# A change to a kernel

A Trainium2 kernel in raw Bass. Each change is traced through the code before it is run; then its result is given, and at the end why.

## The inputs

From the reference program:

~~~python
kernel_name = 'mk_flamingo_gated_d1_seqx_r8_c1d5ba'
~~~

The reference program's inputs, by name, type and shape:

~~~text
x: float32 [16, 128, 128]
ctx_768: float32 [16, 77, 96]
g_xattn: float32 [1]
g_ffn: float32 [1]
L0_xattn_Wq: float32 [128, 128]
L0_xattn_bq: float32 [128]
L0_xattn_Wkv: float32 [256, 96]
L0_xattn_bkv: float32 [256]
L0_xattn_Wo: float32 [128, 128]
L0_xattn_bo: float32 [128]
L0_ffn_Wg: float32 [4, 128, 4]
L0_ffn_bg: float32 [4, 4]
L0_ffn_W1: float32 [4, 128, 512]
L0_ffn_b1: float32 [4, 512]
L0_ffn_W2: float32 [4, 512, 128]
L0_ffn_b2: float32 [4, 128]
~~~

## The kernel

This version passes the check below. Parts that the changes do not touch are left out, as marked.

~~~python
from contextlib import ExitStack
import concourse.bass as bass
from concourse import mybir
P = 128
F32 = mybir.dt.float32
F32R = mybir.dt.float32r
BF16 = mybir.dt.bfloat16
ALU = mybir.AluOpType
ACT = mybir.ActivationFunctionType
AX = mybir.AxisListType
EPS = 1e-5
def flamingo_gated_block(
# ... lines 13 to 30 left out
):
    B, L, D = x.shape
    M, C = ctx_in.shape[1:]
    ROUNDS, _, E = Wg.shape
    F = W1.shape[2]
    H = 16
    DH = D // H
    SCALE = float(DH) ** -0.5
    HQ = 32 // DH
    NQ = P // 32
    N = B * L
    CH = 512
    NC = N // CH
    TC = CH // P
    NF = F // P
    STEPS = ROUNDS * NC
    HM = HQ * M
    PAIRS = STEPS // 2
    TP = 2 * TC
# ... lines 50 to 53 left out
    KC = 3
    RP = -(-HM // KC)
    rows_of = [min(RP, HM - RP * c) for c in range(KC)]
# ... lines 57 to 62 left out
    with ExitStack() as stack:
        def sb(name, shape, dt=F32):
            return stack.enter_context(nc.sbuf_tensor(name, shape, dt))
        def sem(name):
            return stack.enter_context(nc.semaphore(name))
        ps = stack.enter_context(nc.psum_tensor("ps", [P, 8, CH], F32))
        ident = sb("ident", [P, P])
        head_at = sb("head_at", [P, NQ, HQ])
        head_mask = sb("head_mask", [P, HQ])
        row_head = sb("row_head", [P, KC, HQ, DH])
        before = sb("before", [P, E, E])
        after = sb("after", [P, E, E])
        minus_half = sb("minus_half", [P, B])
        gates = sb("gates", [P, 2])
        tgates = sb("tgates", [P, 2])
        NCOL = E * NF + E + 3
        rows_in = sb("rows_in", [NCOL, P])
# ... lines 80 to 88 stand in the diff
        bg_row = sb("bg_row", [P, ROUNDS * E])
        wq_in = sb("wq_in", [P, D])
        wk_in = sb("wk_in", [P, C])
        wv_in = sb("wv_in", [P, C])
        wo_in = sb("wo_in", [P, D])
        wT = sb("wT", [P, 4, P])
# ... lines 95 to 99 left out
        w2_lo = sb("w2_lo", [P, E * NF * D], F32R)
        x_sb = sb("x_sb", [P, B, D])
        x1_sb = x_sb
        stats = sb("stats", [P, B, 6])
        mv = sb("mv", [P, B, 2])
        veps = sb("veps", [P, B])
# ... lines 106 to 113 stand in the diff
        cur = sb("cur", [P, N])
        x_lo = sb("x_lo", [P, NC, CH], F32R)
        x_hi = sb("x_hi", [P, NC, CH], F32R)
        lga = sb("lga", [P, TP, E])
# ... lines 118 to 127 left out
        cwT = sb("cwT", [TP * E, P])
        cwb_even = sb("cwb_even", [P, 2, E, CH])
        attention = ExitStack()
        def early(name, shape, dt=F32):
            return attention.enter_context(nc.sbuf_tensor(name, shape, dt))
        w1_in = early("w1_in", [P, E * F])
        w2_in = early("w2_in", [P, E * NF * D])
        ctx_sb = early("ctx_sb", [M, B, C])
        ctxT = early("ctxT", [C, B, 2, M])
        xnT = early("xnT", [P, 2, CH])
        kT = early("kT", [P, B * M])
        q_hi = early("q_hi", [P, 2, CH], F32R)
        q_lo = early("q_lo", [P, 2, CH], F32R)
# ... lines 141 to 147 stand in the diff
        contrib = sb("contrib", [P, 2, CH])
        g_sb = sb("g_sb", [P, NF, CH])
        h_hi = sb("h_hi", [P, 2, NF, CH], F32R)
        h_lo = sb("h_lo", [P, 2, NF, CH], F32R)
# ... lines 152 to 163 left out
        c_ready = sem("c_ready")
        headmask_ready = sem("headmask_ready")
        tg_ready = sem("tg_ready")
        fill_done = sem("fill_done")
# ... lines 168 to 174 left out
        bo_gated = sem("bo_gated")
        xadd_done = sem("xadd_done")
        job_mm = sem("job_mm")
        job_act = sem("job_act")
        job_dve = sem("job_dve")
        q_hi_done = sem("q_hi_done")
        k_stage = sem("k_stage")
# ... lines 182 to 192 stand in the diff
        wg_split = sem("wg_split")
        xt_done = sem("xt_done")
        cur_ready = sem("cur_ready")
        x_hi_done = sem("x_hi_done")
# ... lines 197 to 215 left out
        SC = 0
# ... lines 217 to 219 left out
        def acc(b):
            return ps[:, 6 + b % 2, :]
# ... lines 222 to 224 left out
        def job(key, reader, bank):
            jobs[key] = (len(jobs), reader, len(readers[reader]) + 1, bank, last_on.get(bank))
            readers[reader].append(key)
            last_on[bank] = key
        job("W", "act", 0)
        job("COLS", "act", 1)
        job(("CTX", 0), "act", 2)
        job(("K", 0), "act", 3)
# ... lines 233 to 253 stand in the diff
            job(key, reader, TB + turn[0] % 2)
            turn[0] += 1
        for b in range(B):
            first, second = between(b)
            next_job(("PT", b, 0), "act")
            for key, reader in first:
                next_job(key, reader)
            next_job(("PT", b, 1), "act")
# ... lines 262 to 267 stand in the diff
                eng.wait_ge(job_act, n)
            elif reader == "dve":
                eng.wait_ge(job_dve, n)
            elif reader == "router":
                eng.wait_ge(gate_step, 2)
            else:
                eng.wait_ge(cwT_moved, 1)
        def written(eng, key):
# ... lines 276 to 282 stand in the diff
            return bank(("CWT", 0))[0:TP * E, 0:P] if q == 0 else ps[0:TP * E, 7, 0:P]
        WP = E * F // 8
        W_AT = 4
        def router_at(u):
            q = u // (2 * E) + 1
            at = u % (2 * E)
# ... lines 289 to 299 left out
        def _(sp):
# ... lines 301 to 309 left out
            sp.dma_start(gates[:, 0:1], g_xattn.rearrange("(o a) -> o a", o=1).to_broadcast([P, 1])).then_inc(gates_ld, 16)
            sp.dma_start(gates[:, 1:2], g_ffn.rearrange("(o a) -> o a", o=1).to_broadcast([P, 1])).then_inc(gates_ld, 16)
            sp.dma_start(bo_in[:, :], bo.unsqueeze(0).to_broadcast([P, D])).then_inc(small_ld, 16)
            load_x(2)
            load_x(3)
            sp.dma_start(bg_row[:, :], bg.rearrange("r e -> (r e)").unsqueeze(0)
                          .to_broadcast([P, ROUNDS * E])).then_inc(moe_ld, 16)
# ... lines 317 to 321 left out
            def spread_weights(q):
# ... lines 323 to 326 left out
                sp.dma_start(cw_d[q % 2], cwT[:, :]).then_inc(cw_st, 16)
                sp.wait_ge(cw_st, 16 * (q + 1))
                for i in (2 * q, 2 * q + 1):
# ... lines 330 to 332 left out
                    sp.dma_start(cwb[c].rearrange("p e n -> p (e n)"),
                                 cw_d[q % 2].rearrange("(i r) p -> i (r p)", i=2)[i % 2].unsqueeze(0)
                                 .to_broadcast([P, E * CH])).then_inc(cwb_ld[c], 16)
# ... lines 336 to 343 left out
        def _(pool):
# ... lines 345 to 357 left out
            nc.gpsimd.affine_select(out=head_at[:, :, :], in_=head_at[:, :, :], compare_op=ALU.is_ge, fill=0.0,
                                    base=DH - 1, pattern=[[32, NQ], [DH, HQ]],
                                    channel_multiplier=-1).then_inc(c_ready, 1)
# ... lines 361 to 364 left out
            nc.gpsimd.affine_select(out=row_head[:, :, :, :], in_=row_head[:, :, :, :], compare_op=ALU.is_ge,
                                    fill=0.0, base=M - 1, pattern=[[-RP, KC], [M, HQ], [0, DH]],
                                    channel_multiplier=-1).then_inc(c_ready, 1)
            nc.gpsimd.affine_select(out=before[:, :, :], in_=before[:, :, :], compare_op=ALU.is_ge, fill=0.0,
                                    base=-1, pattern=[[1, E], [-1, E]], channel_multiplier=0).then_inc(c_ready, 1)
            nc.gpsimd.affine_select(out=after[:, :, :], in_=after[:, :, :], compare_op=ALU.is_ge, fill=0.0,
                                    base=-1, pattern=[[-1, E], [1, E]], channel_multiplier=0).then_inc(c_ready, 1)
            def rstd_of(norm, c):
                n, tt = LN.index((norm, c)) + 1, slice(TC * c, TC * (c + 1))
                pool.wait_ge(mv_ready, TC * n)
                nc.gpsimd.tensor_scalar(veps[:, tt], mv[:, tt, 1], EPS, None, ALU.add).then_inc(veps_ready, 1)
                pool.wait_ge(veps_ready, n)
                nc.gpsimd.tensor_tensor(rstd[:, tt], veps[:, tt], minus_half[:, tt], ALU.pow).then_inc(rstd_ready, 1)
            def normalise(norm, c):
                pool.wait_ge(rstd_ready, LN.index((norm, c)) + 1)
                if norm == 1:
                    written(pool, ("XN", c))
                for b in range(TC * c, TC * (c + 1)):
                    nc.gpsimd.tensor_scalar(xn[:, b, :], x_sb[:, b, :], mv[:, b, 0:1], rstd[:, b:b + 1],
                                            ALU.subtract, ALU.mult).then_inc(xn_ready, 1)
            headm = head_mask[:, :].unsqueeze(2).to_broadcast([P, HQ, M])
            def stage_k(b):
# ... lines 387 to 393 left out
                nc.gpsimd.tensor_tensor(k_f[:, :, :], kb, headm, ALU.mult).then_inc(k_stage, 1)
                nc.gpsimd.tensor_tensor(k_hi[:, s, :].rearrange("p (h m) -> p h m", m=M), kb, headm,
                                        ALU.mult).then_inc(k_stage, 1)
                pool.wait_ge(k_stage, 3 * b + 2)
                nc.gpsimd.tensor_tensor(k_lo[:, s, :], k_f[:, :, :].rearrange("p h m -> p (h m)"), k_hi[:, s, :].bitcast(F32),
                                        ALU.subtract).then_inc(k_stage, 1)
            def add_bias(b):
# ... lines 401 to 403 left out
                if b % TC == 0 and b > 0:
                    pool.wait_ge(xn_ready, TC * LN.index((0, b // TC)))
                nc.gpsimd.tensor_tensor(x_sb[:, b, :], x_sb[:, b, :], bo_row[:, :], ALU.add).then_inc(xadd_done, 1)
            def split_w(p):
                s = slice(p * WP, (p + 1) * WP)
                pool.wait_ge(w_hi, 2 * p + 2)
                nc.gpsimd.tensor_tensor(w1_lo[:, s], w1_in[:, s], w1_hi[:, s].bitcast(F32),
                                        ALU.subtract).then_inc(w_split, 1)
                nc.gpsimd.tensor_tensor(w2_lo[:, s], w2_in[:, s], w2_hi[:, s].bitcast(F32),
                                        ALU.subtract).then_inc(w_split, 1)
            rstd_of(0, 0)
            rstd_of(0, 1)
            pool.wait_ge(headmask_ready, 1)
            stage_k(0)
            stage_k(1)
            normalise(0, 1)
            pool.wait_ge(small_ld, 16)
# ... lines 421 to 435 stand in the diff
            rstd_of(1, NC - 1)
            normalise(1, NC - 1)
        @block.scalar
        def _(act):
            act.dma_start(rows_in[0:E * NF, :], b1.rearrange("e (k p) -> (e k) p", p=P)).then_inc(rows_ld, 16)
            act.dma_start(rows_in[E * NF:E * NF + E, :], b2).then_inc(rows_ld, 16)
            act.dma_start(rows_in[NCOL - 3:NCOL - 2, :], bq.unsqueeze(0)).then_inc(rows_ld, 16)
            for t in range(2):
                act.dma_start(rows_in[NCOL - 2 + t:NCOL - 1 + t, :].rearrange("o (h d) -> o h d", h=H),
                              bkv_v[t].unsqueeze(0)).then_inc(rows_ld, 16)
            for c in range(NC):
# ... lines 447 to 456 stand in the diff
                nc.scalar.activation(ctxT[:, TC * c:TC * (c + 1), :, :],
                                     bank(("CTX", c))[0:C, 0:TC * M].rearrange("p (b m) -> p b m", b=TC)
                                     .unsqueeze(2).to_broadcast([C, TC, 2, M]), ACT.Copy).then_inc(job_act, 1)
            def move_k(c):
                written(act, ("K", c))
                if c == 0:
                    moved(act, "COLS")
                nc.scalar.activation(kT[:, TC * M * c:TC * M * (c + 1)], bank(("K", c))[:, 0:TC * M],
                                     ACT.Identity, bias=bk_c[:, 0:1]).then_inc(job_act, 1)
            def move_xn(c):
                written(act, ("XN", c))
                if c >= 2:
                    written(act, ("Q", c - 2))
                nc.scalar.activation(xnT[:, c % 2, :], bank(("XN", c)), ACT.Copy).then_inc(job_act, 1)
            def stage_q(c):
                written(act, ("Q", c))
# ... lines 473 to 486 stand in the diff
                    act.wait_ge(pv_done, b)
# ... lines 488 to 493 stand in the diff
                    act.wait_ge(moe_ld, 16 * 4)
                nc.scalar.activation(w1_hi[:, w], w1_in[:, w], ACT.Copy).then_inc(w_hi, 1)
                nc.scalar.activation(w2_hi[:, w], w2_in[:, w], ACT.Copy).then_inc(w_hi, 1)
            def move_cur(c):
                if c < NC - 1:
                    written(act, ("XT", c))
                    nc.scalar.activation(cur[:, CH * c:CH * (c + 1)], bank(("XT", c)), ACT.Copy).then_inc(job_act, 1)
                else:
                    act.wait_ge(xt_done, 1)
                    nc.scalar.activation(cur[:, CH * c:CH * (c + 1)], ps[:, 7, :], ACT.Copy).then_inc(cur_ready, 1)
# ... lines 504 to 506 left out
            def move_cwT(q):
# ... lines 508 to 512 left out
                nc.scalar.activation(cwT[:, :], CWT(q), ACT.Copy).then_inc(cwT_moved, 1)
            move_ctx(0)
            move_k(0)
            move_xn(0)
            stage_q(0)
            act.wait_ge(gates_ld, 32)
# ... lines 519 to 546 stand in the diff
                if u >= 1:
                    act.wait_ge(lo_done, NF * (u - 1) + k + 1)
                e = u % E
                nc.scalar.activation(g_sb[:, k, :], ps[:, k, :], ACT.Gelu_apprx_tanh,
                                     bias=b1_c[:, e * NF + k:e * NF + k + 1]).then_inc(gelu_done, 1)
            def high(u, k):
                act.wait_ge(gelu_done, NF * u + k + 1)
                if u >= 2:
                    act.wait_ge(y_done, u - 1)
                nc.scalar.activation(h_hi[:, u % 2, k, :], g_sb[:, k, :], ACT.Copy).then_inc(hi_done, 1)
            def hidden(u):
                gelu(u, 0)
                gelu(u, 1)
                high(u, 0)
                gelu(u, 2)
                high(u, 1)
# ... lines 563 to 573 stand in the diff
                    gate(q)
                if at_move:
                    move_cwT(q)
        @block.vector
        def _(dve):
            nc.vector.memset(v_st[:, :, :, :, :, :], 0.0).then_inc(fill_done, 1)
            def moments(norm, c):
# ... lines 581 to 585 left out
                    nc.vector.bn_stats(stats[:, b, :], x_sb[:, b, :]).then_inc(bn_step, 1)
                dve.wait_ge(bn_step, TC * (LN.index((norm, c)) + 1))
                for b in range(TC * c, TC * (c + 1)):
# ... lines 589 to 595 stand in the diff
                written(dve, ("V", c, k))
                if c >= 2:
                    dve.wait_ge(pv_done, TC * (c - 1))
                n = rows_of[k]
                nc.vector.tensor_tensor(
                    v_st[0:n, c % 2, k, :, :, DH * k:DH * k + PW].rearrange("p b q w -> p (b q) w"),
# ... lines 602 to 626 stand in the diff
                nc.vector.scalar_tensor_tensor(out=x1_sb[:, b, :], in0=acc(b)[:, 2 * L:2 * L + D],
                                               scalar=tgates[:, 0:1], in1=x_sb[:, b, :],
                                               op0=ALU.mult, op1=ALU.add).then_inc(x1_done, 1)
            def split_x(i):
                c = i % NC
                if i < NC - 1:
                    moved(dve, ("XT", c))
                elif i == NC - 1:
                    dve.wait_ge(cur_ready, 1)
                else:
                    dve.wait_ge(added, E * (i - NC) + E)
                    dve.wait_ge(w1_done, E * NF * (i - NC + 1))
                cc = cur[:, c * CH:(c + 1) * CH]
                nc.vector.tensor_copy(x_hi[:, c, :], cc).then_inc(x_hi_done, 1)
                dve.wait_ge(x_hi_done, i + 1)
                nc.vector.tensor_tensor(x_lo[:, c, :], cc, x_hi[:, c, :].bitcast(F32),
                                        ALU.subtract).then_inc(x_split, 1)
            def low(u, k):
                dve.wait_ge(hi_done, NF * u + k + 1)
                if u >= 2:
                    dve.wait_ge(y_done, u - 1)
                nc.vector.tensor_tensor(h_lo[:, u % 2, k, :], g_sb[:, k, :],
                                        h_hi[:, u % 2, k, :].bitcast(F32), ALU.subtract).then_inc(lo_done, 1)
            def share(u):
# ... lines 651 to 655 left out
                nc.vector.scalar_tensor_tensor(out=contrib[:, u % 2, :], in0=ps[:, YB + u % 2, :],
                                               scalar=b2_c[:, e:e + 1], in1=cwb[i % NC][:, e, :],
                                               op0=ALU.add, op1=ALU.mult).then_inc(y_read, 1)
            def add_share(u):
# ... lines 660 to 664 left out
                nc.vector.tensor_tensor(cc, cc, contrib[:, u % 2, :], ALU.add).then_inc(added, 1)
            def router(q):
# ... lines 667 to 706 left out
            def weights(q):
                dve.wait_ge(th_done, q + 1)
                nc.vector.tensor_scalar(wgt[:, :, :], th[:, :, :], 0.5, 0.5, ALU.mult,
                                        ALU.add).then_inc(wgt_done, 1)
# ... lines 711 to 720 left out
            def finish(c):
                dve.wait_ge(fin_mm, c + 1)
                nc.vector.scalar_tensor_tensor(
                    out=out_sb[:, TC * c:TC * (c + 1), :], in0=ps[:, FIN[c], :].rearrange("p (b d) -> p b d", b=TC),
                    scalar=tgates[:, 1:2], in1=x1_sb[:, TC * c:TC * (c + 1), :],
                    op0=ALU.mult, op1=ALU.add).then_inc(fin_done, 1)
            moments(0, 0)
            dve.wait_ge(c_ready, 3)
            nc.vector.tensor_reduce(head_mask[:, :], head_at[:, :, :].rearrange("p q h -> p h q"), AX.X,
                                    ALU.add).then_inc(headmask_ready, 1)
            dve.wait_ge(rstd_ready, 1)
            for b in range(TC):
                nc.vector.tensor_scalar(xn[:, b, :], x_sb[:, b, :], mv[:, b, 0:1], rstd[:, b:b + 1],
                                        ALU.subtract, ALU.mult).then_inc(xn_first, 1)
# ... lines 735 to 790 stand in the diff
                if u + 1 < UNITS:
                    low(u + 1, 0)
                if u >= 1:
# ... lines 794 to 797 left out
                if u + 1 < UNITS:
                    low(u + 1, 1)
                if u % E == 0 and E <= u < UNITS - (NC - 1) * E:
                    split_x(i - 1 + NC)
# ... lines 802 to 808 stand in the diff
                if at_weights:
                    weights(q)
                share(u)
# ... lines 812 to 816 left out
        def _(pe):
            mm = nc.tensor.matmul
            tr = nc.tensor.transpose
# ... lines 820 to 823 left out
            pe.wait_ge(c_ready, 1)
# ... lines 825 to 828 left out
            tr(bank("W")[:, 3 * P:4 * P], wo_in[:, :], ident[:, :]).then_inc(job_mm, 1)
            pe.wait_ge(rows_ld, 16 * 5)
            tr(bank("COLS")[:, 0:NCOL], rows_in[:, :], ident[0:NCOL, 0:NCOL]).then_inc(job_mm, 1)
# ... lines 832 to 838 left out
            def project_k(c):
                key = ("K", c)
                claim(key)
                moved(pe, ("CTX", c))
                mm(bank(key)[:, 0:TC * M].rearrange("p (b m) -> p b m", b=TC), wT[0:C, 1, :],
                   ctxT[:, TC * c:TC * (c + 1), 0, :], start=True, stop=True).then_inc(job_mm, 1)
            def transpose_xn(c):
                key = ("XN", c)
                claim(key)
                if c == 0:
                    pe.wait_ge(xn_first, TC)
                else:
                    pe.wait_ge(xn_ready, TC * LN.index((0, c)))
                for t in range(TC):
                    m = tr(bank(key)[:, t * L:(t + 1) * L], xn[:, TC * c + t, :], ident[:, :])
                m.then_inc(job_mm, 1)
            def project_q(c):
                key = ("Q", c)
                claim(key)
                moved(pe, ("XN", c))
                mm(bank(key), wT[:, 0, :], xnT[:, c % 2, :], start=True, stop=True).then_inc(job_mm, 1)
            def project_v(c, k):
                key = ("V", c, k)
                claim(key)
                n = rows_of[k]
                for t in range(TC):
                    m = mm(bank(key)[0:n, t * NQ * PW:(t + 1) * NQ * PW].rearrange("p (q w) -> p q w", q=NQ),
                           ctxT[:, TC * c + t, :, :].rearrange("p i m -> p (i m)")[:, lead[k]:lead[k] + n],
                           wT[0:C, 2, :].rearrange("p (q w) -> p q w", q=NQ)[:, :, DH * k:DH * k + PW],
                           start=True, stop=True)
                m.then_inc(job_mm, 1)
            passes = ((q_hi, k_hi), (q_hi, k_lo), (q_lo, k_hi))
            def scores(b, half):
                c, at = b // TC, slice(b % TC * L, b % TC * L + L)
                if half == 0:
# ... lines 874 to 880 stand in the diff
                        t = mm(ps[:, SC + q, 0:HM], qs[rows, c % 2, at], ks[rows, b % 2, :],
                               start=n == 0, stop=n == len(passes) - 1)
                t.then_inc(scores_done, 1)
            def transpose_probs(b, g):
                key = ("PT", b, g)
                claim(key)
                pe.wait_ge(exp_done, 2 * b + (1 if g == 0 else 2))
                for k in range(PG):
                    q, c = (PG * g + k) // KC, (PG * g + k) % KC
                    n, at = rows_of[c], q * HM + RP * c
                    t = tr(bank(key)[0:n, k * L:(k + 1) * L], prob[:, b % 2, at:at + n], ident[:, :])
                t.then_inc(job_mm, 1)
            def weigh_values(b):
                c = b // TC
                moved(pe, ("PT", b, 2))
                moved(pe, ("V", c, 2))
                if b == 0:
                    moved(pe, "BO")
                if b >= 2:
                    pe.wait_ge(x1_done, b - 1)
                for k in range(KC):
                    n = rows_of[k]
# ... lines 903 to 914 stand in the diff
            def transpose_x(c):
                if c < NC - 1:
                    claim(("XT", c))
                    into = bank(("XT", c))
                else:
                    into = ps[:, 7, :]
                pe.wait_ge(xn_ready, TC * LN.index((1, c)))
                for t in range(TC):
                    m = tr(into[:, t * L:(t + 1) * L], xn[:, TC * c + t, :], ident[:, :])
                m.then_inc(job_mm if c < NC - 1 else xt_done, 1)
            def logits(q):
# ... lines 926 to 933 left out
                for t in range(TP):
                    o = LG(q)[:, t * 2 * E:(t + 1) * 2 * E]
                    c, at = 2 * q % NC + t // TC, slice(t % TC * P, t % TC * P + P)
# ... lines 937 to 939 left out
            def transpose_weights(q):
                if q == 0:
                    claim(("CWT", 0))
                pe.wait_ge(cw_ready, q + 1)
                if q >= 1:
                    pe.wait_ge(cwT_moved, q)
                tr(CWT(q), cw[:, :, :, :].rearrange("p i e t -> p (i e t)"),
                   ident[:, :]).then_inc(job_mm if q == 0 else cwT_done, 1)
            def up(u):
# ... lines 949 to 951 left out
                for k in range(NF):
# ... lines 953 to 957 left out
                    mm(ps[:, k, :], w1_lo[:, w], x_hi[:, c, :], start=False, stop=True).then_inc(w1_done, 1)
# ... lines 959 to 981 left out
            project_k(0)
            transpose_xn(0)
            project_q(0)
            pe.wait_ge(bv_wide, 1)
            mm(bank("BO")[:, 0:D], bv_w[:, :], wT[:, 3, :], start=True, stop=True).then_inc(job_mm, 1)
# ... lines 987 to 992 stand in the diff
                    scores(b + 1, 0)
# ... lines 994 to 1036 stand in the diff
                if u + 1 < UNITS:
# ... lines 1038 to 1046 stand in the diff
                    logits(q)
                if at_transpose:
                    transpose_weights(q)
                if u % E == 1 and i > STEPS - NC:
# ... lines 1051 to 1055 left out
def kernel(**inputs):
# ... lines 1057 to 1062 left out
    for name in _INS:
        a = _np.ascontiguousarray(inputs[name])
        arrays[f"in_{name}_dram"] = a
        args.append(nc.dram_tensor(f"in_{name}_dram", a.shape, _mybir.dt.from_np(a.dtype), kind="ExternalInput").ap())
    x = inputs["x"]
    args.append(nc.dram_tensor("out_0_dram", x.shape, _mybir.dt.float32, kind="ExternalOutput").ap())
# ... lines 1069 to 1071 left out
~~~

## The check

Each version is built for the chip and then run in the instruction-level simulator with its race detector on. The run must end, and the outputs must be finite and agree with the reference within bounds. A version can fail by a data race, a semaphore race, a deadlock, NaN or inf, wrong values, a read of memory that it has not written, or a refusal by the build. The simulator fills memory that was never written with NaN and refuses most reads of bytes that still belong to an earlier tile. The race detector takes semaphore waits and drains, with what follows from them, as order. Queue order serves between TensorE's matmuls and transposes, except in the row-tile case below; on another engine it does not order a compute instruction's write after an earlier compute instruction's read, whatever the distance. It also counts as data races, when nothing orders them, two engines on one PSUM bank and 32-partition quadrant, reads included; two matmuls from different row tiles of one tiling mode into one bank and quadrant; and two Pool instructions in which different Q7 cores both read or both write the same 16 partitions, the cores being counted from each operand's start partition. A wait on an engine's compute instruction covers its earlier compute instructions. Most reads of SBUF or PSUM bytes last written under another tensor's name are refused, padding included.

## Change 1, to the kernel above

~~~diff
--- before.py
+++ after.py
@@ -80,9 +80,9 @@
         cols = sb("cols", [P, NCOL])
         b1_c = cols[:, 0:E * NF]
         b2_c = cols[:, E * NF:E * NF + E]
-        bq_c = cols[:, NCOL - 3:NCOL - 2]
         bk_c = cols[:, NCOL - 2:NCOL - 1]
         bv_c = cols[:, NCOL - 1:NCOL]
+        bq_s = sb("bq_s", [P, 1])
         bv_w = sb("bv_w", [P, D])
         bo_in = sb("bo_in", [P, D])
         bo_row = sb("bo_row", [P, D])
@@ -106,8 +106,11 @@
         rstd = sb("rstd", [P, B])
         xn = sb("xn", [P, B, D])
         out_sb = xn
-        mx = sb("mx", [P, H])
-        rT_sb = sb("rT_sb", [P, L])
+        least = sb("least", [P, 2, H])
+        den = sb("den", [P, H])
+        rden = sb("rden", [P, H])
+        rden_w = sb("rden_w", [P, 2, D])
+        rT_sb = sb("rT_sb", [P, 2, L])
         oT_sb = sb("oT_sb", [P, 2, L])
         v_st = sb("v_st", [P, 2, KC, TC, NQ, 32])
         probT = sb("probT", [P, NQ * KC, L])
@@ -141,7 +144,6 @@
         k_f = early("k_f", [P, HQ, M])
         k_hi = early("k_hi", [P, 2, HM], F32R)
         k_lo = early("k_lo", [P, 2, HM], F32R)
-        shifted = early("shifted", [P, NQ, HM])
         prob = early("prob", [P, 2, NQ * HM])
         attention.close()
         cwb_odd = sb("cwb_odd", [P, 2, E, CH])
@@ -182,11 +184,13 @@
         w_hi = sem("w_hi")
         w_split = sem("w_split")
         scores_done = sem("scores_done")
-        mx_done = sem("mx_done")
-        sub_done = sem("sub_done")
+        least_done = sem("least_done")
         exp_done = sem("exp_done")
         pv_done = sem("pv_done")
-        rec_done = sem("rec_done")
+        den_done = sem("den_done")
+        rden_done = sem("rden_done")
+        rw_done = sem("rw_done")
+        rT_moved = sem("rT_moved")
         oT_ready = sem("oT_ready")
         wo_done = sem("wo_done")
         x1_done = sem("x1_done")
@@ -233,21 +237,20 @@
         job(("XN", 0), "act", 4)
         job(("Q", 0), "dve", 5)
         job("BO", "dve", 6)
+        job(("V", 0, 0), "dve", 7)
+        job(("V", 0, 1), "dve", 4)
+        job(("V", 0, 2), "dve", 5)
+        XT_AT = (8, 12)
         def between(b):
             c, r = b // TC + 1, b % TC
             first, second = [], []
-            if b == 0:
-                first.append((("V", 0, 0), "dve"))
-                second += [(("V", 0, 1), "dve"), (("V", 0, 2), "dve")]
             if c < NC:
-                first += [[(("CTX", c), "act")], [(("K", c), "act")], [(("Q", c), "dve")], [(("V", c, 1), "dve")]][r]
-                second += [[], [(("XN", c), "act")], [(("V", c, 0), "dve")], [(("V", c, 2), "dve")]][r]
-            if r == TC - 1 and c >= 2:
-                second.append((("XT", c - 2), "act"))
-            if b == B - 3:
+                first += [[(("CTX", c), "act")], [(("XN", c), "act")], [(("V", c, 0), "dve")], [(("V", c, 2), "dve")]][r]
+                second += [[(("K", c), "act")], [(("Q", c), "dve")], [(("V", c, 1), "dve")], []][r]
+            if b in XT_AT:
+                second.append((("XT", XT_AT.index(b)), "act"))
+            if b == B - 2:
                 second.append((("LG", 0), "router"))
-            if b == B - 1:
-                second.append((("CWT", 0), "cwT"))
             return first, second
         turn = [0]
         def next_job(key, reader):
@@ -262,6 +265,8 @@
             next_job(("PT", b, 2), "act")
             for key, reader in second:
                 next_job(key, reader)
+        next_job(("CWT", 0), "cwT")
+        next_job(("XT", 2), "act")
         def moved(eng, key):
             reader, n = jobs[key][1:3]
             if reader == "act":
@@ -276,7 +281,8 @@
             eng.wait_ge(job_mm, jobs[key][0] + 1)
         def bank(key):
             return ps[:, jobs[key][3], :]
-        LN = [(0, 0), (0, 1), (0, 2), (1, 0), (0, 3), (1, 1), (1, 2), (1, 3)]
+        LN = [(0, 0), (0, 1), (0, 2), (0, 3), (1, 0), (1, 1), (1, 2), (1, 3)]
+        POOL_LN = {4: (0, 2), 6: (0, 3), 7: (1, 0), 11: (1, 1), 15: (1, 2)}
         def LG(q):
             return bank(("LG", 0))[:, 0:TP * 2 * E] if q == 0 else ps[:, 6, 0:TP * 2 * E]
         def CWT(q):
@@ -421,15 +427,11 @@
             pool.wait_ge(tg_ready, 1)
             nc.gpsimd.tensor_scalar(bo_in[:, :], bo_in[:, :], tgates[:, 0:1], None, ALU.mult).then_inc(bo_gated, 1)
             for b in range(B):
-                c, r = b // TC, b % TC
-                if r == 0 and 2 <= c + 1 < NC:
-                    rstd_of(0, c + 1)
-                    normalise(0, c + 1)
-                if r == 2 and 1 <= c:
-                    rstd_of(1, c - 1)
-                    normalise(1, c - 1)
                 if b + 2 < B:
                     stage_k(b + 2)
+                if b in POOL_LN:
+                    rstd_of(*POOL_LN[b])
+                    normalise(*POOL_LN[b])
                 add_bias(b)
                 if W_AT <= b < W_AT + 8:
                     split_w(b - W_AT)
@@ -447,10 +449,11 @@
                 act.dma_start(ctx_sb[:, TC * c:TC * c + TC, :],
                               ctx_in.rearrange("b m c -> m b c")[:, TC * c:TC * c + TC, :]).then_inc(ctx_ld[c], 16)
             written(act, "W")
-            nc.scalar.activation(wT[:, 0, :], bank("W")[:, 0:P], ACT.Copy)
+            nc.scalar.activation(wT[:, 0, :], bank("W")[:, 0:P], ACT.Copy, scale=-SCALE)
             nc.scalar.activation(wT[0:C, 1:3, :], bank("W")[0:C, P:3 * P].rearrange("p (a b) -> p a b", a=2), ACT.Copy)
             nc.scalar.activation(wT[:, 3, :], bank("W")[:, 3 * P:4 * P], ACT.Copy).then_inc(job_act, 1)
             written(act, "COLS")
+            nc.scalar.activation(bq_s[:, :], bank("COLS")[:, NCOL - 3:NCOL - 2], ACT.Copy, scale=-SCALE)
             nc.scalar.activation(cols[:, :], bank("COLS")[:, 0:NCOL], ACT.Copy).then_inc(job_act, 1)
             def move_ctx(c):
                 written(act, ("CTX", c))
@@ -473,14 +476,17 @@
                 if c >= 2:
                     act.wait_ge(scores_done, 2 * TC * (c - 1))
                 nc.scalar.activation(q_hi[:, c % 2, :], bank(("Q", c)), ACT.Identity,
-                                     bias=bq_c[:, 0:1]).then_inc(q_hi_done, 1)
+                                     bias=bq_s[:, 0:1]).then_inc(q_hi_done, 1)
             def exponentials(b, half):
-                at = slice(half * 2 * HM, (half + 1) * 2 * HM)
-                act.wait_ge(sub_done, 2 * b + half + 1)
+                act.wait_ge(least_done, 2 * b + half + 1)
                 if b >= 2 and half == 0:
                     written(act, ("PT", b - 2, 2))
-                nc.scalar.activation(prob[:, b % 2, at], shifted[:, :, :].rearrange("p q n -> p (q n)")[:, at],
-                                     ACT.Exp, scale=SCALE).then_inc(exp_done, 1)
+                    act.wait_ge(den_done, b - 1)
+                for h in range(2 * HQ * half, 2 * HQ * (half + 1)):
+                    q, j = h // HQ, h % HQ
+                    t = nc.scalar.activation(prob[:, b % 2, h * M:(h + 1) * M], ps[:, SC + q, j * M:(j + 1) * M],
+                                             ACT.Exp, scale=-1.0, bias=least[:, b % 2, h:h + 1])
+                t.then_inc(exp_done, 1)
             def move_pt(b, g):
                 written(act, ("PT", b, g))
                 if b >= 1:
@@ -488,6 +494,17 @@
                 nc.scalar.activation(probT[0:RP, PG * g:PG * (g + 1), :],
                                      bank(("PT", b, g))[0:RP, :].rearrange("p (c l) -> p c l", l=L),
                                      ACT.Copy).then_inc(job_act, 1)
+            def widen_rden(b):
+                act.wait_ge(rden_done, b + 1)
+                if b >= 2:
+                    act.wait_ge(pv_done, b - 1)
+                nc.scalar.activation(rden_w[:, b % 2, :].rearrange("p (h d) -> p h d", h=H),
+                                     rden[:, :].unsqueeze(2).to_broadcast([P, H, DH]), ACT.Copy).then_inc(rw_done, 1)
+            def move_rT(b):
+                act.wait_ge(pv_done, b + 1)
+                if b >= 2:
+                    act.wait_ge(oT_ready, b - 1)
+                nc.scalar.activation(rT_sb[:, b % 2, :], acc(b)[:, L:2 * L], ACT.Copy).then_inc(rT_moved, 1)
             def split_w(p):
                 w = slice(p * WP, (p + 1) * WP)
                 if p == 0:
@@ -519,28 +536,38 @@
             nc.scalar.activation(tgates[:, :], gates[:, :], ACT.Tanh).then_inc(tg_ready, 1)
             act.wait_ge(c_ready, 1)
             nc.scalar.activation(bv_w[:, :], ident[:, :], ACT.Identity, scale=0.0, bias=bv_c[:, 0:1]).then_inc(bv_wide, 1)
+            exponentials(0, 0)
+            exponentials(0, 1)
             for b in range(B):
                 c, r = b // TC + 1, b % TC
-                exponentials(b, 0)
                 move_pt(b, 0)
+                if b >= 1:
+                    widen_rden(b - 1)
+                if b + 1 < B:
+                    exponentials(b + 1, 0)
                 if c < NC:
                     if r == 0:
                         move_ctx(c)
                     if r == 1:
-                        move_k(c)
-                    if r == 2:
-                        stage_q(c)
-                exponentials(b, 1)
+                        move_xn(c)
                 move_pt(b, 1)
                 move_pt(b, 2)
-                if c < NC and r == 1:
-                    move_xn(c)
-                if r == TC - 1 and c >= 2:
-                    move_cur(c - 2)
+                if b >= 1:
+                    move_rT(b - 1)
+                if b + 1 < B:
+                    exponentials(b + 1, 1)
+                if c < NC:
+                    if r == 0:
+                        move_k(c)
+                    if r == 1:
+                        stage_q(c)
+                if b in XT_AT:
+                    move_cur(XT_AT.index(b))
                 if W_AT <= b < W_AT + 8:
                     split_w(b - W_AT)
-                if b == B - 2:
+                if b == 15:
                     gate(0)
+            widen_rden(B - 1)
             move_cwT(0)
             def gelu(u, k):
                 act.wait_ge(w1_done, NF * u + k + 1)
@@ -563,11 +590,20 @@
                 gelu(u, 3)
                 high(u, 2)
                 high(u, 3)
-            hidden(0)
+            gelu(0, 0)
+            move_rT(B - 1)
+            gelu(0, 1)
+            high(0, 0)
+            gelu(0, 2)
+            high(0, 1)
+            gelu(0, 3)
+            high(0, 2)
+            high(0, 3)
+            move_cur(2)
             for u in range(UNITS):
                 if u + 1 < UNITS:
                     hidden(u + 1)
-                if u == 2:
+                if u == 3:
                     move_cur(NC - 1)
                 q, _, _, at_gate, _, at_move = router_at(u)
                 if at_gate:
@@ -589,7 +625,7 @@
                     nc.vector.bn_aggr(mv[:, b, :], stats[:, b, :]).then_inc(mv_ready, 1)
             def low_q(c):
                 dve.wait_ge(q_hi_done, c + 1)
-                nc.vector.scalar_tensor_tensor(out=q_lo[:, c % 2, :], in0=bank(("Q", c)), scalar=bq_c[:, 0:1],
+                nc.vector.scalar_tensor_tensor(out=q_lo[:, c % 2, :], in0=bank(("Q", c)), scalar=bq_s[:, 0:1],
                                                in1=q_hi[:, c % 2, :].bitcast(F32),
                                                op0=ALU.add, op1=ALU.subtract).then_inc(job_dve, 1)
             def stage_v(c, k):
@@ -602,25 +638,27 @@
                     bank(("V", c, k))[0:n, 0:TC * NQ * PW].rearrange("p (b w) -> p b w", w=PW),
                     row_head[0:n, k, k:k + 2, :].rearrange("p h d -> p (h d)").unsqueeze(1)
                     .to_broadcast([n, TC * NQ, PW]), ALU.mult).then_inc(job_dve, 1)
-            mx_v = mx[:, :].rearrange("p (q h) -> p q h", q=NQ)
-            def shift(b, half):
+            def smallest(b, half):
                 two = slice(2 * half, 2 * half + 2)
                 scores = ps[:, SC + 2 * half:SC + 2 * half + 2, 0:HM].rearrange("p q (h m) -> p q h m", m=M)
                 dve.wait_ge(scores_done, 2 * b + half + 1)
-                nc.vector.tensor_reduce(mx_v[:, two, :], scores, AX.X, ALU.max).then_inc(mx_done, 1)
-                dve.wait_ge(mx_done, 2 * b + half + 1)
+                if b >= 2:
+                    dve.wait_ge(exp_done, 2 * b - 2)
+                nc.vector.tensor_reduce(least[:, b % 2, :].rearrange("p (q h) -> p q h", q=NQ)[:, two, :], scores, AX.X,
+                                        ALU.min).then_inc(least_done, 1)
+            def denominators(b):
+                dve.wait_ge(exp_done, 2 * b + 2)
+                nc.vector.tensor_reduce(den[:, :], prob[:, b % 2, :].rearrange("p (h m) -> p h m", m=M), AX.X,
+                                        ALU.add).then_inc(den_done, 1)
+                dve.wait_ge(den_done, b + 1)
                 if b >= 1:
-                    dve.wait_ge(exp_done, 2 * b + half - 1)
-                nc.vector.tensor_tensor(shifted[:, two, :].rearrange("p q (h m) -> p q h m", m=M), scores,
-                                        mx_v[:, two, :].unsqueeze(3).to_broadcast([P, 2, HQ, M]),
-                                        ALU.subtract).then_inc(sub_done, 1)
+                    dve.wait_ge(rw_done, b)
+                nc.vector.reciprocal(rden[:, :], den[:, :]).then_inc(rden_done, 1)
             def normalise_o(b):
-                dve.wait_ge(pv_done, b + 1)
-                nc.vector.reciprocal(rT_sb[:, :], acc(b)[:, L:2 * L]).then_inc(rec_done, 1)
-                dve.wait_ge(rec_done, b + 1)
+                dve.wait_ge(rT_moved, b + 1)
                 if b >= 2:
                     dve.wait_ge(wo_done, b - 1)
-                nc.vector.tensor_tensor(oT_sb[:, b % 2, :], acc(b)[:, 0:L], rT_sb[:, :], ALU.mult).then_inc(oT_ready, 1)
+                nc.vector.tensor_tensor(oT_sb[:, b % 2, :], acc(b)[:, 0:L], rT_sb[:, b % 2, :], ALU.mult).then_inc(oT_ready, 1)
             def add_residual(b):
                 dve.wait_ge(wo_done, b + 1)
                 dve.wait_ge(xadd_done, b + 1)
@@ -735,56 +773,59 @@
             moments(0, 1)
             moved(dve, "COLS")
             low_q(0)
+            smallest(0, 0)
+            smallest(0, 1)
+            written(dve, "BO")
+            dve.wait_ge(bo_gated, 1)
+            nc.vector.scalar_tensor_tensor(out=bo_row[:, :], in0=bank("BO")[:, 0:D], scalar=tgates[:, 0:1],
+                                           in1=bo_in[:, :], op0=ALU.mult, op1=ALU.add).then_inc(job_dve, 1)
+            dve.wait_ge(fill_done, 1)
+            dve.wait_ge(c_ready, 5)
+            for k in range(KC):
+                stage_v(0, k)
             for b in range(B):
                 c, r = b // TC + 1, b % TC
-                shift(b, 0)
+                if b + 1 < B:
+                    smallest(b + 1, 0)
+                denominators(b)
+                if b + 1 < B:
+                    smallest(b + 1, 1)
                 if b >= 2:
                     add_residual(b - 2)
-                if b == 0:
-                    written(dve, "BO")
-                    dve.wait_ge(bo_gated, 1)
-                    nc.vector.scalar_tensor_tensor(out=bo_row[:, :], in0=bank("BO")[:, 0:D], scalar=tgates[:, 0:1],
-                                                   in1=bo_in[:, :], op0=ALU.mult, op1=ALU.add).then_inc(job_dve, 1)
-                    dve.wait_ge(fill_done, 1)
-                    dve.wait_ge(c_ready, 5)
-                    stage_v(0, 0)
-                if c < NC and r == 2:
-                    low_q(c)
-                if c < NC and r == 3:
-                    stage_v(c, 1)
-                shift(b, 1)
                 if b >= 1:
                     normalise_o(b - 1)
-                if b == 0:
-                    stage_v(0, 1)
-                    stage_v(0, 2)
-                if c < NC and r == 2:
-                    stage_v(c, 0)
-                if c < NC and r == 3:
-                    stage_v(c, 2)
-                if r == 3 and 1 <= c < NC - 1:
+                if c < NC:
+                    if r == 2:
+                        low_q(c)
+                        stage_v(c, 0)
+                    if r == 3:
+                        stage_v(c, 1)
+                        stage_v(c, 2)
+                if r == 2 and 1 <= c < NC - 1:
                     moments(0, c + 1)
-                if r == 1 and c >= 2:
+                if r == 2 and c >= 2:
                     moments(1, c - 2)
-                if r == 0 and c >= 3:
-                    split_x(c - 3)
+                if b == 9:
+                    split_x(0)
+                if b == 13:
+                    split_x(1)
+                if b == 14:
+                    router(0)
+                if b == 15:
+                    weights(0)
                 if b == W_AT:
                     dve.wait_ge(moe_ld, 16 * 4)
                     nc.vector.tensor_copy(wg_s[:, :, 0, :], wg_in[:, :, :]).then_inc(wg_split, 1)
                     dve.wait_ge(wg_split, 1)
                     nc.vector.tensor_tensor(wg_s[:, :, 1, :], wg_in[:, :, :], wg_s[:, :, 0, :].bitcast(F32),
                                             ALU.subtract).then_inc(wg_split, 1)
-                if b == B - 3:
-                    router(0)
-                if b == B - 2:
-                    weights(0)
             add_residual(B - 2)
             low(0, 0)
             normalise_o(B - 1)
             low(0, 1)
             low(0, 2)
+            low(0, 3)
             split_x(NC - 2)
-            low(0, 3)
             for u in range(UNITS):
                 i = u // E
                 q, _, at_router, _, at_weights, _ = router_at(u)
@@ -802,7 +843,7 @@
                 if u + 1 < UNITS:
                     low(u + 1, 2)
                     low(u + 1, 3)
-                if u == 2:
+                if u == 3:
                     split_x(NC - 1)
                 if at_router:
                     router(q)
@@ -874,7 +915,7 @@
                     moved(pe, ("Q", c))
                     pe.wait_ge(k_stage, 3 * b + 3)
                 if b >= 1:
-                    pe.wait_ge(sub_done, 2 * b - 1 + half)
+                    pe.wait_ge(exp_done, 2 * b - 1 + half)
                 for n, (qs, ks) in enumerate(passes):
                     for q in (2 * half, 2 * half + 1):
                         rows = slice(32 * q, 32 * q + 32)
@@ -903,12 +944,9 @@
                     for q in range(NQ):
                         mm(acc(b)[32 * q:32 * q + 32, 0:L], v_st[0:n, c % 2, k, b % TC, q, :],
                            probT[0:n, KC * q + k, :], start=k == 0, stop=k == KC - 1)
-                for k in range(KC):
-                    n = rows_of[k]
-                    for q in range(NQ):
-                        t = mm(acc(b)[32 * q:32 * q + 32, L:2 * L], row_head[0:n, k, :, :].rearrange("p h d -> p (h d)"),
-                               probT[0:n, KC * q + k, :], start=k == 0, stop=k == KC - 1)
-                t.then_inc(pv_done, 1)
+            def transpose_rden(b):
+                pe.wait_ge(rw_done, b + 1)
+                tr(acc(b)[:, L:2 * L], rden_w[:, b % 2, :], ident[:, :]).then_inc(pv_done, 1)
             def project_o(b):
                 pe.wait_ge(oT_ready, b + 1)
                 mm(acc(b)[:, 2 * L:2 * L + D], oT_sb[:, b % 2, :], wT[:, 3, :], start=True, stop=True).then_inc(wo_done, 1)
@@ -987,6 +1025,8 @@
             moved(pe, "COLS")
             scores(0, 0)
             scores(0, 1)
+            for k in range(KC):
+                project_v(0, k)
             for b in range(B):
                 c, r = b // TC + 1, b % TC
                 if b + 1 < B:
@@ -994,43 +1034,42 @@
                 if b >= 1:
                     weigh_values(b - 1)
                 transpose_probs(b, 0)
-                if b == 0:
-                    project_v(0, 0)
                 if c < NC:
                     if r == 0:
                         transpose_ctx(c)
-                    if r == 1:
-                        project_k(c)
-                    if r == 2:
-                        project_q(c)
-                    if r == 3:
-                        project_v(c, 1)
-                if b + 1 < B:
-                    scores(b + 1, 1)
-                transpose_probs(b, 1)
-                transpose_probs(b, 2)
-                if b >= 1:
-                    project_o(b - 1)
-                if b == 0:
-                    project_v(0, 1)
-                    project_v(0, 2)
-                if c < NC:
                     if r == 1:
                         transpose_xn(c)
                     if r == 2:
                         project_v(c, 0)
                     if r == 3:
                         project_v(c, 2)
-                if r == TC - 1 and c >= 2:
-                    transpose_x(c - 2)
-                if b == B - 3:
+                if b + 1 < B:
+                    scores(b + 1, 1)
+                if b >= 1:
+                    transpose_rden(b - 1)
+                transpose_probs(b, 1)
+                transpose_probs(b, 2)
+                if b >= 2:
+                    project_o(b - 2)
+                if c < NC:
+                    if r == 0:
+                        project_k(c)
+                    if r == 1:
+                        project_q(c)
+                    if r == 2:
+                        project_v(c, 1)
+                if b in XT_AT:
+                    transpose_x(XT_AT.index(b))
+                if b == B - 2:
                     logits(0)
-                if b == B - 1:
-                    transpose_weights(0)
+            weigh_values(B - 1)
+            transpose_rden(B - 1)
+            project_o(B - 2)
+            transpose_weights(0)
+            transpose_x(2)
             pe.wait_ge(w_split, 16)
-            pe.wait_ge(sub_done, 2 * B)
+            pe.wait_ge(exp_done, 2 * B)
             up(0)
-            weigh_values(B - 1)
             for u in range(UNITS):
                 i = u // E
                 q, at_logits, _, _, _, at_transpose = router_at(u)
@@ -1038,9 +1077,9 @@
                     up(u + 1)
                 if u == 0:
                     project_o(B - 1)
-                    moved(pe, ("XT", NC - 2))
+                    moved(pe, ("XT", 2))
                     pe.wait_ge(cwT_moved, 1)
-                if u == 2:
+                if u == 3:
                     pe.wait_ge(x1_done, B)
                     transpose_x(NC - 1)
                 if at_logits:
~~~

### Trace

1. Hunks in order.
- `cols`: `bq_c` goes, `bq_s` [P,1] is added.
- `mx` goes. `least`, `den`, `rden`, `rden_w` are added, and `rT_sb` becomes two slots.
- `shifted` is dropped.
- Semaphores: `mx_done`, `sub_done`, `rec_done` go. `least_done`, `den_done`, `rden_done`, `rw_done`, `rT_moved` come.
- Job table: V(0,k) get banks 7, 4, 5. `between` is reordered, and CWT and XT 2 come last.
- `LN` is reordered, with `POOL_LN` for the Pool loop.
- ACT: Wq and bq are scaled by -SCALE. Exp runs per head straight from PSUM banks SC+q. `widen_rden` and `move_rT` are new, and the loop is reordered.
- DVE: `smallest` and `denominators` replace `shift`. `normalise_o` waits on `rT_moved`.
- PE: the denominator matmuls are replaced by `transpose_rden`, which now carries `pv_done`. Loop and tail are reordered, and `u == 2` becomes `u == 3`.

2. `bq_s` and the sign. ACT writes `bq_s` just before the `cols` copy that raises `job_act`. DVE does `moved(dve, "COLS")` before `low_q(0)`, which covers the earlier ACT instruction. ACT's own read in `stage_q(0)` follows `written(act, ("Q", 0))`, and PE issued Q 0 after `moved(pe, ("XN", 0))`, a later ACT job. Scores become -SCALE·s, `least` is their minimum, and Exp with scale -1 and bias `least` gives exp(SCALE·s - SCALE·max). The values agree.

3. Shapes. x gives D = 128 (transposes with `ident`), H = 16, so DH = 8, HQ = 4, NQ = 4. Half 0 runs h = 0..7, banks SC+0 and SC+1. `h * M` equals q·HM + j·M, the layout that `transpose_probs` reads. This closes.

4. `least` and the score banks. `smallest(b, ·)` for b ≥ 2 waits `exp_done` ≥ 2b-2, which is both halves of b-2, so its slot is free. `scores(b, half)` waits `exp_done` ≥ 2b-1+half, and each Exp group waits `least_done`, so both readers of the bank are finished. Closed by `pe.wait_ge(exp_done, 2 * b - 1 + half)`.

5. `den` has one slot: can the reduce of b = 1 overwrite it while `reciprocal(0)` still reads? `denominators(1)` waits `exp_done` ≥ 4. The fourth Exp group waited `least_done` ≥ 4, raised by `smallest(1, 1)`, issued on DVE after `reciprocal(0)`. A wait on it covers the reciprocal. Closed.

6. Job order at b = 0. The table says PT(0,0), CTX 1, PT(0,1), PT(0,2), K 1. PE issues these in that order, and ACT moves them in that order. V(0,0..2) are staged by DVE before its loop. The order agrees, so no job count is off here.

7. `pv_done`, who raises it now? The removed block ended in `t.then_inc(pv_done, 1)` after the denominator matmuls. The only raiser left in the changed code is `tr(acc(b)[:, L:2 * L], rden_w[:, b % 2, :], ident[:, :]).then_inc(pv_done, 1)`, preceded by `pe.wait_ge(rw_done, b + 1)`. `rw_done` is raised only by `widen_rden(b)` on ACT.
Who waits for it? `move_pt(b, g)` keeps `if b >= 1:` with `act.wait_ge(pv_done, b)`, since `probT` has one slot.

8. ACT by hand.
- Before the loop: `exponentials(0,0)` and `exponentials(0,1)`.
- b = 0: `move_pt(0,0)` has no `pv_done` wait, then `exponentials(1,0)`, `move_ctx(1)`, `move_pt(0,1)`, `move_pt(0,2)`, `exponentials(1,1)`, `move_k(1)`. No `widen_rden`, since `if b >= 1` is false.
- b = 1: first `move_pt(1, 0)`, which waits `pv_done` ≥ 1. After it comes `widen_rden(0)`, which would raise `rw_done` to 1.

9. PE by hand at b = 1: `scores(2, 0)`, `weigh_values(0)`, `transpose_probs(1, 0)`, `transpose_xn(1)`, `scores(2, 1)`, `transpose_rden(0)`. The last waits `rw_done` ≥ 1. Could an earlier instruction raise `pv_done`? `weigh_values(0)` now ends with the numerator matmuls and carries no increment. So `pv_done` is 0 until `transpose_rden(0)` runs.

10. The cycle: ACT at `move_pt(1, 0)` needs `pv_done` ≥ 1. That needs `transpose_rden(0)`, which needs `rw_done` ≥ 1. That needs `widen_rden(0)`, behind `move_pt(1, 0)` in ACT's own stream. The Trainium skill's PSUM page calls the ScalarE queue strict FIFO, so the later instruction cannot pass. No schedule avoids this.

11. Could the wait belong to another function? The printed `act.wait_ge(pv_done, b)` stands directly under the `if b >= 1:` of `move_pt`, and the following lines write `probT`. It is in force for every g, g = 0 included.

12. A second place: DVE at b = 2 runs `smallest(3, 1)` before `low_q(1)`. PE at b = 2 issues `project_v(1, 0)` before `scores(3, 1)`. The turn of Q 1 is 9 and of V(1,0) is 11, so both use the same one of the two rotating banks. The body of `claim` is left out. If it waits for the bank's previous reader, as the stored `last_on` entry suggests, this is another cycle, one round later. It is not needed for the verdict.

13. Do races come earlier? In rounds 0 and 1, `prob` slot reuse has not begun, `rden` is written once, and `acc(0)` is touched by PE alone. Steps 2 to 5 close the rest of the early accesses that were examined.

14. Weighing: the ACT and PE cycle of step 10 is certain and is met at b = 1. Step 12 is a later, likely one of the same kind. The forecast is that the run stops with ACT on `pv_done` and PE on `rw_done`.

Verdict before the run: it deadlocks (chance of passing: 2 in 100).

### Result

The version deadlocked.

~~~text
DeadlockException: Deadlock detected!
simulate(): machine quiescent with 10 timeline(s) still parked — deadlock:
  Core 0: PE waits for ACT, ACT waits for PE.
  Core 0: PE is stuck at I-4628 (Matmult, kernel.py:949): rw_done (Sem142) is 0 and must be >= 1. ACT I-470 (Activation, kernel.py:501) would add 1, but comes 1 instruction after I-468, where ACT is stuck; 15 more instructions would add to it.
  Core 0: ACT is stuck at I-468 (Activation, kernel.py:494): pv_done (Sem139) is 0 and must be >= 1. PE I-4628 (Matmult, kernel.py:949) would add 1, but PE is stuck at it; 15 more instructions would add to it.
  Core 0: PL is stuck at I-216 (EventSemaphore, just before kernel.py:400): scores_done (Sem136) is 6 and must be >= 8. PE I-4652 (Matmult, kernel.py:922) would add 1, but comes 19 instructions after I-4628, where PE is stuck; 25 more instructions would add to it.
  Core 0: SP is stuck at I-68 (DMACopy, kernel.py:333): cwT_moved (Sem158) is 0 and must be >= 1. ACT I-1018 (Activation, kernel.py:530) would add 1, but comes 418 instructions after I-468, where ACT is stuck; 7 more instructions would add to it.
  Core 0: DVE is stuck at I-2648 (Reciprocal, kernel.py:656): rw_done (Sem142) is 
~~~

## Trying a fix

Steps 7 to 10 found it: ACT I-468 wants `pv_done` >= 1 and PE I-4628 wants `rw_done` >= 1, which I-470, behind I-468, would add. `widen_rden(b - 1)` must precede `move_pt(b, 0)`. Step 12's DVE order, likely the same slip, needs staging ahead of `smallest(b + 1, 1)`.

~~~diff
--- before.py
+++ after.py
@@ -541,7 +541,7 @@
             for b in range(B):
                 c, r = b // TC + 1, b % TC
-                move_pt(b, 0)
                 if b >= 1:
                     widen_rden(b - 1)
+                move_pt(b, 0)
                 if b + 1 < B:
                     exponentials(b + 1, 0)
@@ -789,10 +789,4 @@
                     smallest(b + 1, 0)
                 denominators(b)
-                if b + 1 < B:
-                    smallest(b + 1, 1)
-                if b >= 2:
-                    add_residual(b - 2)
-                if b >= 1:
-                    normalise_o(b - 1)
                 if c < NC:
                     if r == 2:
@@ -802,4 +796,10 @@
                         stage_v(c, 1)
                         stage_v(c, 2)
+                if b + 1 < B:
+                    smallest(b + 1, 1)
+                if b >= 2:
+                    add_residual(b - 2)
+                if b >= 1:
+                    normalise_o(b - 1)
                 if r == 2 and 1 <= c < NC - 1:
                     moments(0, c + 1)
~~~

`widen_rden(b - 1)` then needs only `rden_done`, raised one DVE round earlier, so `transpose_rden(b - 1)` can free `probT`. The staging of Q and V then precedes `smallest(b + 1, 1)`, `add_residual` and `normalise_o`, whose producers PE issues behind the bank claims. The job order on each engine is unchanged. The risk is in left-out lines: the router's positions after the move to `u == 3`, and races in the tail that the deadlock hid. A pass is more likely than not. Chance of passing: 72 in 100.

The patched version passed the check.

The pass confirms that the two moves together end the deadlock; neither ran alone, so the second, which rests on the left-out `claim`, is not proven. The patched version was not run on a chip. The forecast's "needs only `rden_done`" is false: from block 2 on, `widen_rden` also waits on `pv_done`. The patch cures the fault but leaves `probT` held until `transpose_rden`; an increment after the numerator matmuls, with another semaphore for the transpose, would release it before the transpose.

## Why change 1 failed

The code decides this: the increment that says "`probT` has been read" must not depend on work that is queued after a wait that needs this same increment. Before the change the last denominator matmul, the last reader of `probT`, raised `pv_done` and waited for nothing from ACT's next round. A chip would hang too (not run): the semaphore cycle is in the program, and the Trainium skill's PSUM page states that the ScalarE queue is strict FIFO.

The trace in hindsight. Steps 7 to 10 decided it. `scores_done` at 6 also fits step 9: `scores(2, 1)` had run.

Step 13 is false as worded for "rounds 0 and 1". `exponentials(2, 0)` in round 1 reuses `prob` slot 0, `denominators(1)` writes `rden` a second time, and `move_rT(0)` and `normalise_o(0)` read `acc(0)`. The closing waits of these were not examined there, but a deadlock stops the run first, so the verdict stands.

Step 12 recounts right: turns 9 and 11 share a bank. It rests on the left-out `claim`, and neither result settles it. The patched version lacks that cycle, since `low_q(1)` stands before `smallest(3, 1)`.

To carry over. When a removed block carried a semaphore increment, list every wait on that semaphore with what it protects. Then check, count by count, that the new raiser does not depend on an instruction queued behind a wait that needs this very increment. An instruction behind a wait for an earlier count is allowed: in the patched version `widen_rden(b - 1)` stands behind the wait of `move_pt(b - 1, 0)`.
